# A change to a kernel

A Trainium2 kernel in raw Bass. Each change is traced through the code before it is run; then its result is given, and at the end why.

## The inputs

The reference program's inputs, by name, type and shape:

~~~text
L0_attn_hidden_states: float32 [2, 2048, 128]
L0_attn_Wq: float32 [128, 128]
L0_attn_bq: float32 [128]
L0_attn_Wk: float32 [128, 128]
L0_attn_bk: float32 [128]
L0_attn_Wv: float32 [128, 128]
L0_attn_bv: float32 [128]
L0_attn_Wo: float32 [128, 128]
L0_attn_bo: float32 [128]
L0_attn_Wtq: float32 [2, 128]
L0_attn_btq: float32 [2]
L0_attn_Wfq: float32 [128, 2]
L0_attn_bfq: float32 [128]
L0_ffn_router_w: float32 [16, 128]
L0_ffn_bias: float32 [16]
L0_ffn_gate_w: float32 [16, 128, 128]
L0_ffn_up_w: float32 [16, 128, 128]
L0_ffn_down_w: float32 [16, 128, 128]
L0_ffn_sh_gate_w: float32 [128, 256]
L0_ffn_sh_up_w: float32 [128, 256]
L0_ffn_sh_down_w: float32 [256, 128]
L0_c: float32 [2, 128]
L0_wmod: float32 [128, 768]
~~~

## The kernel

This version passes the check below. Parts that the changes do not touch are left out, as marked.

~~~python
from contextlib import ExitStack
import numpy as np
import concourse.bass as bass
from concourse import mybir
F32 = mybir.dt.float32
BF16 = mybir.dt.bfloat16
F16 = mybir.dt.float16
U32 = mybir.dt.uint32
ALU = mybir.AluOpType
ACT = mybir.ActivationFunctionType
X = mybir.AxisListType.X
P = 128
NB = 2
N = 2048
BLK = N // P
W = 512
CH = N // W
PER = W // P
E = 16
NS = 2
EX = E + NS
GRP = 4
EPG = E // GRP
TOP = 4
SCALE = 2.5
EPS = 1e-5
NEAR = 0.25
WEDGE = 2.4417243e-4
HUGE = float(2.0 ** 90)
HUGER = float(2.0 ** 110)
FEAT = 27
TINY = 1e-30
QK_UP = 16.0
H_UP = 32.0
W_UP = 64.0
G_UP = 32.0
ROWS = 3
PIECE = EX // 2
STEPS = EX * CH
HELD = 4
STATS = 0
NORM = STATS + CH
QUERIES = 9
POSITIONS = 10
FEATURES = 17
SPREAD = 19
VALUES = {21: (0,), 22: (1,), 23: (2,), 24: (3,)}
BASE = 18
PIECES = 25
CHUNKS_ROW = [i // PER + 1 for i in range(BLK)]
CHUNKS_BEFORE = [sum(CHUNKS_ROW[:i]) for i in range(BLK + 1)]
NCH = CHUNKS_BEFORE[BLK]
CHUNKS = [(i, c) for i in range(BLK) for c in range(CHUNKS_ROW[i])]
EXP_AT = {n + CHUNKS_ROW[i]: n for n, (i, c) in enumerate(CHUNKS)}
TURN_AT = {n + CHUNKS_ROW[i] + 1: n for n, (i, c) in enumerate(CHUNKS)}
RISE_AT = {CHUNKS_BEFORE[i - ROWS + 1] + CHUNKS_ROW[i - ROWS]: i for i in range(ROWS, BLK)}
MEASURES_AT = {0: [2]}
for slot, i in RISE_AT.items():
    for c in range(CHUNKS_ROW[i]):
        MEASURES_AT.setdefault(slot + c, []).append(CHUNKS_BEFORE[i] + c)
PRODUCT_AT = {slot + 1: n for slot, n in TURN_AT.items()}
FINISH_AT = {slot + 1: CHUNKS[n][0] for slot, n in PRODUCT_AT.items() if CHUNKS[n][1] == CHUNKS_ROW[CHUNKS[n][0]] - 1}
SLOTS = max(FINISH_AT) + 1
ROOT_AT = {slot: i // PER for slot, i in FINISH_AT.items() if i % PER == PER - 1}
NORM_AT = {slot + 2: g for slot, g in ROOT_AT.items() if g < CH - 1}
SHIFT_AT = {slot + 1: g for slot, g in NORM_AT.items()}
SPLIT_AT = {slot + 1: g for slot, g in SHIFT_AT.items()}
BASE_PARTS = 3
BASE_AT = {first + every * n: (g, n) for g, first, every in ((1, 0, 1), (2, 8, 2), (3, 20, 2)) for n in range(BASE_PARTS)}
THIRD = PIECE // 3
WEIGHTS_AT = {first + n: (1 + lot, n) for lot, first in enumerate((3, 13, 25)) for n in range(3)}
PROJECTIONS = (((0, 5), (4, 3), (5, 7), (1, 5), (6, 7), (2, 5), (7, 7), (3, 5)),
               tuple((m, m % 2) for m in range(2 * CH)))
LATE_PROJECTIONS = {0: (4, 5), 1: (6,), 2: (7,)}
LATE_VALUES = {0: 1, 1: 2, 2: 3}
SINGLE = (0,)
EARLY = (0, (CH - 1) * PER)
LAST = ((CH - 1) * PER, BLK)
ROUTE_PARTS = 6
FINE = 2
POOL_FROM = CHUNKS_BEFORE[14]
LOGITS_AT = max(SPLIT_AT) + 1
ROUTE_AT = {SLOTS - 4 - ROUTE_PARTS + n: n for n in range(ROUTE_PARTS)}
COMB_AT = {SLOTS - CH + 1 + n: n for n in range(CH - 1)}
HELD_WEIGHTS = 3
DOWN_PIECE = PER
DOWN_PIECES = -(-EX // DOWN_PIECE)
DOWN_AT = CHUNKS_BEFORE[BLK] + 1
ADDS = E + 1
LATE_STEPS = 5 + ROUTE_PARTS
SPREAD_PARTS = {6 + 4 * n: n for n in range(FINE * ROUTE_PARTS)}
LATE_END = max(SPREAD_PARTS) + 1
class Chain:
    def __init__(self, engine, semaphore):
        self.engine, self.semaphore, self.n = engine, semaphore, 0
    def step(self, instruction):
        instruction.then_inc(self.semaphore, 1)
        self.n += 1
    def settle(self):
        self.engine.wait_ge(self.semaphore, self.n)
def build(nc, hs, Wq, bq, Wk, bk, Wv, bv, Wo, bo, Wtq, btq, Wfq, bfq, router_w, router_b,
          gate_w, up_w, down_w, sh_gate_w, sh_up_w, sh_down_w, cvec, wmod, out):
    ctx = ExitStack()
    shares = nc.dram_tensor("shares", (E, N), F32, kind="Internal").ap()
    with ctx:
        def sb(name, shape, dt=F32):
            return ctx.enter_context(nc.sbuf_tensor(name, shape, dt))
        def sem(name):
            return ctx.enter_context(nc.semaphore(name))
        bank = [ctx.enter_context(nc.psum_tensor(f"bank{i}", [P, W], F32)) for i in range(8)]
        wv = sb("wv", [P, P])
        wT = sb("wT", [P, 3, P])
        rT = sb("rT", [P, 2, E], F16); colu = sb("colu", [P, 2])
        tqT = sb("tqT", [P, 2])
        wfq = sb("wfq", [P, 2])
        cols = sb("cols", [P, 5])
        btq_bc = sb("btq_bc", [P, 2])
        rb_bc = sb("rb_bc", [P, E])
        sc = sb("sc", [P, NB])
        md = sb("md", [P, 6, NB])
        tcol = sb("tcol", [P, NB, 6]); gsgn = sb("gsgn", [P, 2, NB]); gmag = sb("gmag", [P, 2, NB])
        spread_cols = sb("spread_cols", [P, NB, 6, P])
        terms = spread_cols[:, :, 0:4, :]
        vh = sb("vh", [P, NB, P])
        x3 = sb("x3", [P, 3])
        stage = sb("stage", [P, 2, PIECE, P])
        wg = sb("wg", [P, 2, EX, P], F16); wu = sb("wu", [P, 2, EX, P], F16); wd = sb("wd", [P, EX, P])
        ident = sb("ident", [P, P]); identb = sb("identb", [P, P], BF16)
        minus = sb("minus", [P, P], BF16)
        causal = sb("causal", [P, P], BF16)
        ones = sb("ones", [P, P])
        selx = sb("selx", [FEAT, P], BF16); sely = sb("sely", [FEAT, P], BF16)
        vw = sb("vw", [P, 5])
        x = sb("x", [P, NB * BLK, P])
        hT = sb("hT", [P, N])
        qT = sb("qT", [P, 2, N], F16); kT = sb("kT", [P, 2, N], F16)
        h2 = sb("h2", [P, 2, N], F16)
        v = sb("v", [P, BLK, P])
        xb = sb("xb", [P, N]); yb = sb("yb", [P, N])
        pen = sb("pen", [P, 2, W], BF16); dx = sb("dx", [P, 2, W])
        row = sb("row", [P, ROWS, N])
        diag = row[:, 0, 0:NB * 6 * P].rearrange("p (n d) -> p n d", d=P)
        wm = row[:, 1, 0:6 * P]
        wq, wk, wo = (row[:, 1, k * P:(k + 1) * P] for k in range(6, 9))
        rw, wtq, c2, sc2 = (row[0:m, 2, k * P:(k + 1) * P] for k, m in enumerate((E, 2, NB, NB)))
        wd_high, wd_low = (row[:, k, 0:EX * P // 2].bitcast(F16).rearrange("p (e d) -> p e d", e=EX) for k in (1, 2))
        xn = sb("xn", [P, BLK, P])
        ptr = sb("ptr", [P, 2, W])
        st = sb("st", [P, BLK, 6]); mv = sb("mv", [P, BLK, 2])
        ve = sb("ve", [P, BLK]); rs = sb("rs", [P, BLK]); mneg = sb("mneg", [P, BLK]); nmr = sb("nmr", [P, BLK]); runit = sb("runit", [P, BLK])
        minus_half = sb("minus_half", [P, BLK]); half = sb("half", [P, 1])
        w_up = sb("w_up", [P, 1])
        warm = sb("warm", [P, 1])
        qp = sb("qp", [P, BLK, 2]); qc = sb("qc", [P, BLK, 2]); sq = sb("sq", [P, BLK, 2])
        nrm = sb("nrm", [P, BLK]); unit = sb("unit", [P, BLK, 2])
        part = sb("part", [P, 2]); mean = sb("mean", [P, 2])
        mom = sb("mom", [P, 5, BLK]); mpart = sb("mpart", [P, 5]); msum = sb("msum", [P, 5])
        m2 = sb("m2", [P, 5]); var = sb("var", [P, 1]); sdv = sb("sdv", [P, 1])
        thr = sb("thr", [P, 1])
        quant = sb("quant", [P, BLK, 5])
        rest = sb("rest", [P, BLK, 5])
        parts = sb("parts", [P, 3, BLK, 5], BF16)
        fl = sb("fl", [P, BLK, FEAT], BF16); fr = sb("fr", [P, BLK, FEAT], BF16)
        flT = sb("flT", [FEAT, N], BF16); frT = sb("frT", [FEAT, N], BF16)
        nxi = sb("nxi", [P, BLK]); nyi = sb("nyi", [P, BLK])
        mx = sb("mx", [P, BLK, CH]); nmx = sb("nmx", [P, BLK])
        rsum = sb("rsum", [P, BLK, CH]); rinv = sb("rinv", [P, BLK])
        sig = sb("sig", [P, BLK, E]); score = sb("score", [P, BLK, E])
        pm = sb("pm", [P, BLK, GRP, 2, 2]); ps2 = sb("ps2", [P, BLK, GRP, 2]); ps3 = sb("ps3", [P, BLK, GRP, 2])
        gs = sb("gs", [P, BLK, GRP])
        gcmp = pm[:, :, :, :, :].rearrange("p i g a n -> p i g (a n)")
        geq = sb("geq", [P, BLK, GRP, GRP])
        hits = pm[:, :, :, :, :].rearrange("p i g a n -> p i (g a n)")
        hit = geq[:, :, :, :].rearrange("p i g o -> p i (g o)")
        tri = sb("tri", [P, GRP, GRP])
        grank = sb("grank", [P, BLK, GRP]); gsel = sb("gsel", [P, BLK, GRP])
        best = sb("best", [P, BLK, 8]); bidx = sb("bidx", [P, BLK, 8], U32); bf = sb("bf", [P, BLK, 8])
        iota = sb("iota", [P, E]); iotai = sb("iotai", [P, E], mybir.dt.int32)
        wsum = sb("wsum", [P, BLK]); comb = sb("comb", [P, BLK, E])
        combT = sb("combT", [E, 2, W])
        sg = stage[:, 0, 0:2 * PER, :].rearrange("p (n k) d -> p n (k d)", n=2)
        act_g = stage[:, 1, 0:2 * PER, :].rearrange("p (n k) d -> p n (k d)", n=2)
        sw = sb("sw", [P, 2, W]); hid = sb("hid", [P, 2, W])
        gp = sb("gp", [P, HELD, 2, W], F16)
        wb = gp[:, 0:HELD_WEIGHTS, :, :].rearrange("p r h t -> p r (h t)").bitcast(F32)
        ysb = sb("ysb", [P, W])
        mod_loaded = sem("mod_loaded"); mats_loaded = sem("mats_loaded"); cols_loaded = sem("cols_loaded")
        x_loaded = [sem(f"x_loaded{g}") for g in range(CH)]; next_loaded = sem("next_loaded")
        ident_ready = sem("ident_ready"); consts_ready = sem("consts_ready"); pool_step = sem("pool_step")
        set_pe = sem("set_pe")
        set_act = sem("set_act")
        set_dve = sem("set_dve")
        dve_step = sem("dve_step")
        root_asked = sem("root_asked"); root_ready = sem("root_ready")
        stage_loaded = [sem(f"stage_loaded{n}") for n in range(2)]; stage_used = sem("stage_used")
        high_ready = sem("high_ready")
        mix_high = sem("mix_high"); mix_split = sem("mix_split")
        act_high = sem("act_high"); act_split = sem("act_split")
        norm_ready = sem("norm_ready"); norm_turned = sem("norm_turned"); h_ready = sem("h_ready")
        pos_ready = sem("pos_ready")
        part_ready = sem("part_ready"); part_summed = sem("part_summed")
        q_made = sem("q_made"); q_ready = sem("q_ready")
        unit_ready = sem("unit_ready"); base_ready = sem("base_ready")
        feat_ready = sem("feat_ready"); feat_turned = sem("feat_turned")
        feat_copied = [sem(f"feat_copied{n}") for n in range(2)]
        v_made = sem("v_made"); v_ready = sem("v_ready")
        spread_made = [sem(f"spread_made{n}") for n in range(2)]
        spread_ready = [sem(f"spread_ready{n}") for n in range(2)]
        dist_made = sem("dist_made"); dist_used = sem("dist_used")
        scores_made = sem("scores_made"); scores_masked = sem("scores_masked")
        rise_ready = sem("rise_ready")
        dx_ready = sem("dx_ready")
        measure_ready = sem("measure_ready")
        max_ready = sem("max_ready"); probs_ready = sem("probs_ready")
        probs_turned = sem("probs_turned"); turned_copied = sem("turned_copied")
        turned_used = sem("turned_used"); row_ready = sem("row_ready")
        logits_made = sem("logits_made"); sig_ready = sem("sig_ready")
        comb_ready = sem("comb_ready"); comb_turned = sem("comb_turned"); comb_copied = sem("comb_copied")
        comb_stored = [sem(f"comb_stored{c}") for c in range(CH)]; wd_loaded = sem("wd_loaded"); wd_high_ready = sem("wd_high_ready")
        wd_scaled = sem("wd_scaled"); wd_ready = sem("wd_ready"); cols_spread = sem("cols_spread"); cols_made = sem("cols_made")
        gate_made = sem("gate_made"); up_made = sem("up_made"); down_made = sem("down_made")
        weight_loaded = [sem(f"weight_loaded{n}") for n in range(HELD_WEIGHTS)]
        silu_ready = sem("silu_ready")
        hidden_ready = sem("hidden_ready"); silu_weighted = sem("silu_weighted"); act_ready = sem("act_ready")
        y_copied = sem("y_copied"); y_turned = sem("y_turned")
        expert_added = sem("expert_added"); out_ready = sem("out_ready"); stored = sem("stored")
        block = ctx.enter_context(nc.Block())
        def batch_view(t):
            return t.rearrange("b (n p) d -> p (b n) d", p=P)
        def run(first, inputs, attention, step, late, finish=None):
            first()
            for n in range(SLOTS):
                if finish:
                    finish(0, n)
                attention(0, n)
            for s in range(NB * STEPS + 3):
                b, t = divmod(s, STEPS)
                if finish and b + 1 < NB and 0 <= t - PIECES < SLOTS:
                    finish(b + 1, t - PIECES)
                step(s)
                if b < NB and t < (LATE_STEPS if b + 1 < NB else LATE_END):
                    late(b, t)
                if b + 1 < NB:
                    n = t - PIECES
                    if n < 0:
                        inputs(b + 1, t)
                    if 0 <= n < SLOTS:
                        attention(b + 1, n)
        def ring(b, which, n):
            first, second = ((0, 3), (1, 4), (2, 5), (7, 6))[which]
            return bank[second if behind(b, which) == 2 and n % 2 else first]
        def by_pool(b, m):
            return b > 0 or m >= POOL_FROM
        def pooled(b, m):
            return b * NCH + m - POOL_FROM + 1
        def gate_bank(s):
            return bank[((3, 5) if smooth(s) else (3, 2))[s % 2]]
        def up_bank(s):
            return bank[4 if smooth(s) else (4, 5)[s % 2]]
        def adds_before(d):
            n = d - (NB - 1) * STEPS
            return ADDS * (n // EX) + min(n % EX, E)
        def down_bank(s):
            return bank[6 if smooth(s) else adds_before(s) % 2]
        def down_piece(q):
            lot = slice(q * DOWN_PIECE, min((q + 1) * DOWN_PIECE, EX))
            held = dx[:, q % 2, 0:(lot.stop - lot.start) * P].rearrange("p (e d) -> p e d", d=P)
            return lot, held
        def norm_bank(which, g):
            if which == 0:
                return bank[g % 2]
            return bank[7 if g == CH - 1 else 2]
        def value_bank(b, g):
            return bank[(6 if g else 4) if b == 0 else g % 2]
        def root(b, what, g=0):
            if b == 0:
                return {"norm": 1 + g, "unit": CH + 1, "deviation": CH + 2, "mix": CH + 3 + g}[what]
            return 2 * CH + 2 + {"norm": 1, "unit": 2, "deviation": 3, "mix": 4 + g}[what]
        def xn_block(which, g, k):
            return xn[:, (g if which == 0 else g % 2) * PER + k, :]
        def turned_features(n):
            return (frT, flT)[n // 2][:, (n % 2) * 8 * P:(n % 2 + 1) * 8 * P]
        FEAT_BANK = ((2, 0, 1, 6), (2, 0, 1, 2))
        def spread_bank(b, g):
            return bank[(2, 6)[g % 2] if b == 0 else 2]
        def behind(b, which):
            return 2 if b == 0 and which not in SINGLE else 1
        def smooth(s):
            return s < (NB - 1) * STEPS
        def ends_chunk(s, lag):
            return s >= lag and (s - lag) % EX == EX - 1
# ... lines 292 to 320 left out
            def store_shares(c):
                sp.wait_ge(comb_copied, c + 1)
                sp.dma_start(shares[:, c * W:(c + 1) * W], combT[:, c % 2, :]).then_inc(comb_stored[c], 16)
            def store_result(f):
                if f < (NB - 1) * CH:
                    sp.wait_ge(out_ready, f + 1)
                else:
                    sp.wait_ge(expert_added, ADDS * (f - (NB - 1) * CH + 1))
                sp.dma_start(batch_view(out)[:, f * PER:(f + 1) * PER, :],
                             x[:, f * PER:(f + 1) * PER, :]).then_inc(stored, 16)
# ... lines 331 to 388 left out
            def power(dst, src, exponent, count):
                pool.wait_ge(root_asked, count)
                pool.tensor_tensor(dst, src, exponent, ALU.pow).then_inc(root_ready, 1)
            def norm_root(lot, count):
                pool.wait_ge(root_asked, count)
                chain.step(pool.tensor_tensor(rs[:, lot], ve[:, lot], minus_half[:, lot], ALU.pow)); chain.settle()
                pool.tensor_tensor(nmr[:, lot], mneg[:, lot], rs[:, lot], ALU.mult).then_inc(root_ready, 1)
# ... lines 396 to 417 left out
                def spread(n):
                    return terms[:, b, n:n + 1, :].broadcast_to([P, PER, P])
# ... lines 420 to 431 left out
            def measure(b, m):
                i, c = CHUNKS[m]
                w = min(W, (i + 1) * P - c * W)
                pool.wait_ge(dx_ready, pooled(b, m))
                o = row[:, i % ROWS, c * W:c * W + w]
                pool.tensor_tensor(o, o, dx[:, pooled(b, m) % 2, 0:w], ALU.subtract).then_inc(measure_ready, 1)
            def first():
                for g in range(CH):
                    norm_root(slice(g * PER, (g + 1) * PER), root(0, "norm", g))
                for third in range(3):
                    split(0, third)
                power(runit[:, :], nrm[:, :], minus_half[:, :], root(0, "unit"))
                power(sdv[:, :], var[:, :], half[:, :], root(0, "deviation"))
                pool.wait_ge(feat_ready, 1)
                for part_of in range(BASE_PARTS):
                    base(0, 0, part_of)
# ... lines 448 to 460 left out
            def attention(b, n):
                for m in MEASURES_AT.get(n, ()):
                    if by_pool(b, m):
                        measure(b, m)
                if n in ROOT_AT:
                    lot = slice(ROOT_AT[n] * PER, (ROOT_AT[n] + 1) * PER)
                    norm_root(lot, root(b, "mix", ROOT_AT[n]))
                if n in BASE_AT:
                    base(b, *BASE_AT[n])
                if b == 0 and n in WEIGHTS_AT:
                    split(*WEIGHTS_AT[n])
            def weigh(s):
                e = s % EX
                n = E * (s // EX) + e
                if e >= E:
                    return
                pool.wait_ge(hidden_ready, s + 1)
                pool.wait_ge(weight_loaded[n % HELD_WEIGHTS], 16 * (n // HELD_WEIGHTS + 1))
                if s >= 2:
                    pool.wait_ge(act_ready, s - 1)
                pool.tensor_tensor(sw[:, s % 2, :], hid[:, s % 2, :], wb[:, n % HELD_WEIGHTS, :], ALU.mult)\
                    .then_inc(silu_weighted, 1)
            def step(s):
                if s == 0:
                    weigh(0)
                if smooth(s + 1):
                    weigh(s + 1)
                n = s - (NB - 1) * STEPS
                if 0 <= n < STEPS:
                    pool.wait_ge(act_high, n + 1)
                    if n >= HELD:
                        pool.wait_ge(down_made, s - HELD + 1)
                    pool.tensor_tensor(gp[:, n % HELD, 1, :], act_g[:, s % 2, :], gp[:, n % HELD, 0, :], ALU.subtract)\
                        .then_inc(act_split, 1)
            def late(b, t):
                pass
            run(first, inputs, attention, step, late)
        @block.scalar
        def _(act):
# ... lines 500 to 505 left out
            def shift(b, which, g):
                act.wait_ge(norm_turned, 2 * CH * b + which * CH + g + 1)
                src = norm_bank(which, g)
                act.activation(hT[:, g * W:(g + 1) * W], src[:, :], ACT.Identity,
                               bias=md[:, 3 * which, b:b + 1], scale=md[:, 3 * which + 1, b:b + 1])\
                   .then_inc(h_ready, 1)
            def layer_norm(b, which, g):
                act.wait_ge(root_ready, root(b, ("norm", "mix")[which], g))
                if which or b:
                    act.wait_ge(norm_turned, 2 * CH * b + which * CH + g - 1)
                for k in range(PER):
                    i = g * PER + k
                    act.activation(xn_block(which, g, k), x[:, b * BLK + i, :], ACT.Identity,
                                   bias=nmr[:, i:i + 1], scale=rs[:, i:i + 1]).then_inc(norm_ready, 1)
# ... lines 520 to 532 left out
            def mixture_input(b, g):
                shift(b, 1, g)
                act.wait_ge(h_ready, 2 * CH * b + CH + g + 1)
                if b:
                    act.wait_ge(up_made, STEPS * (b - 1) + EX * (g + 1))
                lot = slice(g * W, (g + 1) * W)
                act.mul(h2[:, 0, lot], hT[:, lot], H_UP).then_inc(mix_high, 1)
            def project_high(b, p):
                m, at = PROJECTIONS[b][p]
                act.wait_ge(q_made, 2 * CH * b + p + 1)
                act.activation((qT, kT)[m // CH][:, 0, m % CH * W:(m % CH + 1) * W], bank[at][:, :],
                               ACT.Identity, bias=colu[:, m // CH:m // CH + 1]).then_inc(high_ready, 1)
            def value(b, g):
                act.wait_ge(v_made, CH * b + g + 1)
                act.copy(v[:, g * PER:(g + 1) * PER, :], value_bank(b, g)[:, :]).then_inc(v_ready, 1)
            def copy_features(b, n):
                act.wait_ge(feat_turned, 4 * b + n + 1)
                act.copy(turned_features(n), bank[FEAT_BANK[b][n]][0:FEAT, :].bitcast(BF16))\
                   .then_inc(feat_copied[0], 1)
            def copy_spread(b, g):
                act.wait_ge(spread_made[1], CH * b + g + 1)
                act.copy(yb[:, g * W:(g + 1) * W], bank[g % 2][:, :]).then_inc(spread_ready[1], 1)
            def first_rises(b):
                for m in range(2):
                    act.wait_ge(spread_ready[m], CH * (b + 1))
                for m in range(2):
                    rise(b, m)
# ... lines 560 to 600 left out
            def attention(b, n):
# ... lines 602 to 622 left out
                if n in NORM_AT:
                    layer_norm(b, 1, NORM_AT[n])
                if n in SHIFT_AT:
                    mixture_input(b, SHIFT_AT[n])
                if n == LOGITS_AT:
                    sigmoid(b, EARLY, bank[2], 0)
# ... lines 629 to 634 left out
            def sigmoid(b, lot, src, n):
                act.wait_ge(logits_made, 2 * b + n + 1)
                act.activation(sig[:, lot[0]:lot[1], :], src[:, 0:(lot[1] - lot[0]) * E], ACT.Tanh,
                               scale=0.5 / (H_UP * W_UP)).then_inc(sig_ready, 1)
            def late(b, t):
                if t == 0:
                    layer_norm(b, 1, CH - 1)
                if t == 1:
                    mixture_input(b, CH - 1)
                if t == 3:
                    sigmoid(b, LAST, bank[7], 1)
            def silu(s):
                act.wait_ge(gate_made, s + 1)
                if s >= 2:
                    if smooth(s - 2):
                        act.wait_ge(hidden_ready, s - 1)
                    else:
                        act.wait_ge(act_ready, s - 1)
                func, half_of = (ACT.Tanh, 0.5) if smooth(s) else (ACT.Silu, 1.0)
                act.activation(sg[:, s % 2, :], gate_bank(s)[:, :], func, scale=half_of / (H_UP * W_UP))\
                   .then_inc(silu_ready, 1)
# ... lines 656 to 678 left out
        def _(pe):
# ... lines 680 to 683 left out
            def modulation(js, dst):
                for n, j in enumerate(js):
                    last = mm(dst[:, NB * n:NB * (n + 1)], wm[:, j * P:(j + 1) * P], sc[:, :], start=True, stop=True)
                return last
            pe.wait_ge(mod_loaded, 32)
            pe.wait_ge(set_dve, 1)
            modulation((0, 1), bank[5]).then_inc(set_pe, 1)
            modulation((2, 3, 4, 5), bank[7])
            def pair(out_bank, weights, data, start=True, stop=True):
                mm(out_bank, weights[0], data[0], start=start, stop=False)
                mm(out_bank, weights[0], data[1], start=False, stop=False)
                return mm(out_bank, weights[1], data[0], start=False, stop=stop)
            def turn_norm(b, which, g):
                if which == 0 and g >= 2:
                    pe.wait_ge(h_ready, 2 * CH * b + g - 1)
                pe.wait_ge(norm_ready, 2 * BLK * b + which * BLK + (g + 1) * PER)
                dst = norm_bank(which, g)
                for k in range(PER):
                    last = pe.transpose(dst[:, k * P:(k + 1) * P], xn_block(which, g, k), ident[:, :])
                last.then_inc(norm_turned, 1)
            def token_positions(b, g):
                pe.wait_ge(h_ready, 2 * CH * b + g + 1)
                for i in range(g * PER, (g + 1) * PER):
                    last = mm(bank[2][:, 2 * i:2 * i + 2], hT[:, i * P:(i + 1) * P], tqT[:, :],
                              start=True, stop=True)
                if g == CH - 1:
                    last.then_inc(pos_ready, 1)
            def sum_parts(b, n):
                pe.wait_ge(part_ready, 2 * b + n + 1)
                src = (part, mpart)[n]
                mm(bank[2][:, 0:src.shape[1]], ones[:, :], src[:, :], start=True, stop=True).then_inc(part_summed, 1)
            def project(b, p):
                m, at = PROJECTIONS[b][p]
                before = [k for k in range(p) if PROJECTIONS[b][k][1] == at]
                if before:
                    pe.wait_ge(q_ready, 2 * CH * b + before[-1] + 1)
                mm(bank[at][:, :], wT[:, m // CH, :], hT[:, m % CH * W:(m % CH + 1) * W],
                   start=True, stop=True).then_inc(q_made, 1)
            def value(b, g):
                if g >= 2:
                    pe.wait_ge(v_ready, CH * b + g - (1 if b else 0))
                for j, i in enumerate(range(g * PER, (g + 1) * PER)):
                    last = mm(value_bank(b, g)[:, j * P:(j + 1) * P], hT[:, i * P:(i + 1) * P], vh[:, b, :],
                              start=True, stop=True)
                last.then_inc(v_made, 1)
            def turn_features(b, n):
                for j in range(8):
                    last = pe.transpose(bank[FEAT_BANK[b][n]][0:FEAT, :].bitcast(BF16)[:, j * P:(j + 1) * P],
                                        (fr, fl)[n // 2][:, (n % 2) * 8 + j, :], identb[:, :])
                last.then_inc(feat_turned, 1)
            def spread(b, g):
                lot = frT[:, g * W:(g + 1) * W]
                if g >= 2:
                    pe.wait_ge(spread_ready[1], CH * b + g - 1)
                mm(bank[g % 2][:, :], sely[:, :], lot, start=True, stop=True).then_inc(spread_made[1], 1)
                back = 2 if b == 0 else 1
                if g >= back:
                    pe.wait_ge(spread_ready[0], CH * b + g - back + 1)
                mm(spread_bank(b, g)[:, :], selx[:, :], lot, start=True, stop=True).then_inc(spread_made[0], 1)
            def spread_columns(n, at):
                mm(bank[at][:, :], ones[:, :], diag[:, n * PER:(n + 1) * PER, :].rearrange("p n d -> p (n d)"),
                   start=True, stop=True).then_inc(cols_made, 1)
            def turn_weights_in():
                pe.wait_ge(mats_loaded, 16 * 6)
                pe.transpose(bank[3][:, 0:2], wtq[:, :], ident[0:2, 0:2])
                for n, w in enumerate((wq, wk, wo)):
                    pe.transpose(bank[6][:, n * P:(n + 1) * P], w[:, :], ident[:, :])
                pe.transpose(bank[3][:, 2:2 + E], rw[:, :], ident[0:E, 0:E]).then_inc(set_pe, 1)
            def first():
                turn_norm(0, 0, 0)
                turn_weights_in()
                turn_norm(0, 0, 1)
                pe.wait_ge(set_dve, 3)
                mm(bank[4][:, 0:P], wv[:, :], wT[:, 2, :], start=True, stop=True)
                mm(bank[4][:, P:P + 1], wT[:, 2, :], cols[:, 2:3], start=True, stop=True).then_inc(set_pe, 1)
                token_positions(0, 0)
                turn_norm(0, 0, 2)
                token_positions(0, 1)
                turn_norm(0, 0, 3)
                token_positions(0, 2)
                token_positions(0, 3)
                pe.wait_ge(consts_ready, 1)
                sum_parts(0, 0)
                sum_parts(0, 1)
                pe.wait_ge(set_dve, 4)
                spread_columns(0, 7)
                spread_columns(1, 3)
                spread_columns(2, 6)
                project(0, 0)
                pe.wait_ge(cols_spread, 2)
                project(0, 1)
                pe.wait_ge(feat_ready, 1)
                for n in range(4):
                    if n == 3:
                        pe.wait_ge(cols_spread, 3)
                    turn_features(0, n)
                project(0, 2)
                for m in range(2):
                    pe.wait_ge(feat_copied[m], 2)
                spread(0, 0)
                spread(0, 1)
                project(0, 3)
                pe.wait_ge(set_dve, 5)
                value(0, 0)
                spread(0, 2)
                spread(0, 3)
            def inputs(b, k):
                if NORM < k <= NORM + CH:
                    turn_norm(b, 0, k - NORM - 1)
                if NORM + 2 <= k < NORM + 2 + CH:
                    token_positions(b, k - NORM - 2)
                if k == POSITIONS + 1:
                    sum_parts(b, 0)
                if k == POSITIONS + 3:
                    sum_parts(b, 1)
                if QUERIES <= k < QUERIES + 2 * CH:
                    project(b, k - QUERIES)
                if k in VALUES:
                    if VALUES[k][0] == 0:
                        pe.wait_ge(spread_ready[1], CH * (b + 1))
                    for g in VALUES[k]:
                        value(b, g)
                if k in (FEATURES, FEATURES + 1):
                    pe.wait_ge(feat_ready, b + 1)
                    for n in (2 * (k - FEATURES), 2 * (k - FEATURES) + 1):
                        if n == 1:
                            pe.wait_ge(q_ready, 2 * CH * b + 2 * CH - 1)
                        if n == 2:
                            pe.wait_ge(q_ready, 2 * CH * (b + 1))
                        if n == 3:
                            pe.wait_ge(feat_copied[0], 2 * b + 1)
                        turn_features(b, n)
                if k in (SPREAD, SPREAD + 1):
                    for m in range(2):
                        pe.wait_ge(feat_copied[m], 2 * (b + 1))
                    for g in (2 * (k - SPREAD), 2 * (k - SPREAD) + 1):
                        spread(b, g)
            def attention(b, n):
                if n == 0:
                    pe.wait_ge(spread_ready[0], CH * (b + 1))
                    pe.wait_ge(spread_ready[1], CH * (b + 1))
                    if b:
                        pe.wait_ge(v_ready, CH * (b + 1))
                if n == 1 and b == 0:
                    pe.wait_ge(v_ready, 1)
                if n < NCH and b == 0 and CHUNKS[n][1] == 0 and CHUNKS[n][0] % PER == 0:
                    pe.wait_ge(q_ready, 2 * (CHUNKS[n][0] // PER + 1))
                if n < NCH:
                    i, c = CHUNKS[n]
                    w = min(W, (i + 1) * P - c * W)
                    if n >= behind(b, 1):
                        pe.wait_ge(dist_used, NCH * b + n - behind(b, 1) + 1)
                    d = ring(b, 1, n)
                    diag = c == CHUNKS_ROW[i] - 1
                    last = mm(d[:, 0:w], flT[:, i * P:(i + 1) * P], frT[:, c * W:c * W + w], start=True, stop=not diag)
                    if diag:
                        last = mm(d[:, w - P:w], minus[:, :], causal[:, :], start=False, stop=True)
                    last.then_inc(dist_made, 1)
                    if n >= behind(b, 0):
                        pe.wait_ge(scores_masked, NCH * b + n - behind(b, 0) + 1)
                    pair(ring(b, 0, n)[:, 0:w], [qT[:, h, i * P:(i + 1) * P] for h in range(2)],
                         [kT[:, h, c * W:c * W + w] for h in range(2)]).then_inc(scores_made, 1)
                if b == 0 and n in LATE_PROJECTIONS:
                    for p in LATE_PROJECTIONS[n]:
                        project(b, p)
                    value(b, LATE_VALUES[n])
                if n in TURN_AT:
                    m = TURN_AT[n]
                    i, g = CHUNKS[m]
                    if b == 0 and m == 1:
                        pe.wait_ge(q_ready, 2 * CH)
                    pe.wait_ge(probs_ready, NCH * b + m + 1)
                    if m >= behind(b, 2):
                        pe.wait_ge(turned_copied, NCH * b + m - behind(b, 2) + 1)
                    norms, combs = sum(at < n for at in SHIFT_AT), sum(at < n for at in COMB_AT)
                    if norms:
                        pe.wait_ge(h_ready, 2 * CH * b + CH + norms)
                    if n > LOGITS_AT:
                        pe.wait_ge(sig_ready, 2 * b + 1)
                    if combs and b == 0:
                        pe.wait_ge(comb_copied, combs)
                    for k in range(min(PER, i + 1 - g * PER)):
                        j = g * PER + k
                        last = pe.transpose(ring(b, 2, m)[:, k * P:(k + 1) * P],
                                            row[:, i % ROWS, j * P:(j + 1) * P], ident[:, :])
                    last.then_inc(probs_turned, 1)
                if n in PRODUCT_AT:
                    m = PRODUCT_AT[n]
                    i, g = CHUNKS[m]
                    pe.wait_ge(turned_copied, NCH * b + m + 1)
                    if i == 0 and b:
                        pe.wait_ge(comb_copied, CH)
                    if m == 1 and b == 0:
                        pe.wait_ge(v_ready, CH)
                    if g == 0 and i >= behind(b, 3):
                        pe.wait_ge(row_ready, BLK * b + i - behind(b, 3) + 1)
                    for k in range(min(PER, i + 1 - g * PER)):
                        j = g * PER + k
                        last = mm(ring(b, 3, i)[:, 0:P], ptr[:, m % 2, k * P:(k + 1) * P], v[:, j, :],
                                  start=(j == 0), stop=(j == i))
                    last.then_inc(turned_used, 1)
                if n in SHIFT_AT or n == LOGITS_AT or (n in COMB_AT and b == 0):
                    turned = sum(at <= n for at in TURN_AT)
                    if b == 0 and n in SHIFT_AT and (turned - 1) % 2:
                        turned -= 1
                    pe.wait_ge(turned_copied, NCH * b + turned)
                if n in SHIFT_AT:
                    turn_norm(b, 1, SHIFT_AT[n])
                if n == LOGITS_AT:
                    logits(b, EARLY, bank[2])
                if n in COMB_AT and b == 0:
                    if COMB_AT[n] == 0:
                        pe.wait_ge(comb_ready, 1)
                    else:
                        pe.wait_ge(comb_copied, COMB_AT[n])
                    turn_weights(COMB_AT[n], bank[2])
            def logits(b, lot, dst):
                pe.wait_ge(mix_split, CH * b + lot[1] // PER)
                for i in range(*lot):
                    last = pair(dst[:, (i - lot[0]) * E:(i - lot[0] + 1) * E],
                                [h2[:, h, i * P:(i + 1) * P] for h in range(2)], [rT[:, h, :] for h in range(2)])
                last.then_inc(logits_made, 1)
            def turn_weights(c, dst):
                for k in range(PER):
                    last = pe.transpose(dst[0:E, k * P:(k + 1) * P], comb[:, c * PER + k, :], ident[:, :])
                last.then_inc(comb_turned, 1)
            def late(b, t):
                if t == 1:
                    pe.wait_ge(row_ready, BLK * (b + 1))
                    turn_norm(b, 1, CH - 1)
                if t == 3:
                    logits(b, LAST, bank[7])
                if t == LATE_STEPS - 1 and b == 0:
                    pe.wait_ge(comb_ready, 2)
                    turn_weights(CH - 1, bank[7])
            def step(s):
                b, e, c = s // STEPS, s % EX, s // EX % CH
                data = [h2[:, h, c * W:(c + 1) * W] for h in range(2)]
                if s == 0:
                    pe.wait_ge(scores_masked, NCH)
                    pe.wait_ge(turned_copied, NCH)
                    pe.wait_ge(row_ready, BLK)
                    pe.wait_ge(stage_used, 4)
                    pe.wait_ge(wd_loaded, 32)
                def gate(s):
                    e, c = s % EX, s // EX % CH
                    if e == 0 and c in (0, CH - 1):
                        pe.wait_ge(mix_split, CH * (s // STEPS) + (CH if c else CH - 1))
                    if s == (NB - 1) * STEPS + 1:
                        pe.wait_ge(turned_copied, NB * NCH)
                    elif s >= 2 and smooth(s - 2):
                        pe.wait_ge(hidden_ready, s - 1)
                    elif s >= 2:
                        pe.wait_ge(silu_ready, s - 1)
                    pair(gate_bank(s)[:, :], [wg[:, h, e, :] for h in range(2)],
                         [h2[:, h, c * W:(c + 1) * W] for h in range(2)]).then_inc(gate_made, 1)
                if s == 0:
                    gate(0)
                if s + 1 < NB * STEPS:
                    gate(s + 1)
                def up():
                    if s and smooth(s - 1):
                        pe.wait_ge(act_ready, s)
                    elif s and smooth(s - 2):
                        pe.wait_ge(hidden_ready, s - 1)
                    elif s:
                        pe.wait_ge(act_ready, s - 1)
                    pair(up_bank(s)[:, :], [wu[:, h, e, :] for h in range(2)], data).then_inc(up_made, 1)
                if ends_chunk(s, 3) and smooth(s - 3):
                    f = (s - 3) // EX
                    pe.wait_ge(y_copied, f + 1)
                    for k in range(PER):
                        last = pe.transpose(bank[6][:, k * P:(k + 1) * P], ysb[:, k * P:(k + 1) * P], ident[:, :])
                    last.then_inc(y_turned, 1)
                    if s < NB * STEPS:
                        up()
                if s >= 2 and smooth(s - 2):
                    d = s - 2
                    pe.wait_ge(act_ready, d + 1)
                    if d % EX == 0 and d:
                        pe.wait_ge(out_ready, d // EX)
                    mm(bank[6][:, :], wd[:, d % EX, :], act_g[:, d % 2, :], start=(d % EX == 0),
                       stop=(d % EX == EX - 1)).then_inc(down_made, 1)
                if not smooth(s - 3):
                    d = s - 3
                    n = d - (NB - 1) * STEPS
                    pe.wait_ge(act_split, n + 1)
                    if n == 0:
                        pe.wait_ge(wd_ready, DOWN_PIECES)
                        pe.wait_ge(scores_masked, NB * NCH)
                        pe.wait_ge(dist_used, NB * NCH)
                    if d % EX != E:
                        if adds_before(d) >= 2:
                            pe.wait_ge(expert_added, adds_before(d) - 1)
                        both = (d - 1, d) if d % EX > E else (d,)
                        for k in range(PER):
                            for at in both:
                                last = pair(down_bank(d)[:, k * P:(k + 1) * P],
                                            [gp[:, (at - (NB - 1) * STEPS) % HELD, h, k * P:(k + 1) * P] for h in range(2)],
                                            [half_of[:, at % EX, :] for half_of in (wd_high, wd_low)],
                                            start=at == both[0], stop=at == d)
                        last.then_inc(down_made, len(both))
                if s < NB * STEPS and not (ends_chunk(s, 3) and smooth(s - 3)):
                    up()
            run(first, inputs, attention, step, late)
        @block.vector
        def _(dve):
            chain = Chain(dve, dve_step)
            step, settle = chain.step, chain.settle
            def ask_root(lot, answered):
                settle()
                if answered:
                    dve.wait_ge(root_ready, answered)
                step(dve.tensor_scalar(mneg[:, lot], mv[:, lot, 0], -1.0, None, ALU.mult)); settle()
                dve.tensor_scalar(ve[:, lot], mv[:, lot, 1], EPS, None, ALU.add).then_inc(root_asked, 1)
            def input_stats(b, g):
                if b == 0:
                    dve.wait_ge(x_loaded[g], 16)
                elif g == 0:
                    dve.wait_ge(next_loaded, 16)
                blocks = range(g * PER, (g + 1) * PER)
                for i in blocks:
                    step(dve.bn_stats(st[:, i, :], x[:, b * BLK + i, :]))
                settle()
                for i in blocks:
                    step(dve.bn_aggr(mv[:, i, :], st[:, i, :]))
                if b == 0:
                    ask_root(slice(blocks.start, blocks.stop), 0)
                elif g == CH - 1:
                    ask_root(slice(0, BLK), root(b, "norm") - 1)
            def modulation_columns():
                dve.wait_ge(set_pe, 1)
                step(dve.tensor_copy(sc[:, :], bank[7][:, 0:NB])); settle()
                dve.sem_inc(set_dve, 1)
            def norm_columns():
                dve.wait_ge(set_pe, 2)
                step(dve.tensor_copy(md[:, 0:2, :], bank[5][:, 0:2 * NB])); settle()
                step(dve.tensor_scalar(md[:, 1, :], md[:, 1, :], 1.0, None, ALU.add)); settle()
                dve.sem_inc(set_dve, 1)
            def weights():
                dve.wait_ge(set_pe, 3)
                dve.wait_ge(cols_loaded, 16 * 8)
                step(dve.tensor_copy(tqT[:, :], bank[3][:, 0:2]))
                step(dve.tensor_copy(wT[:, 2, :], bank[6][:, 2 * P:3 * P]))
                step(dve.tensor_scalar(wT[:, 0:2, :], bank[6][:, 0:2 * P], QK_UP, None, ALU.mult))
                step(dve.tensor_scalar(colu[:, :], cols[:, 0:2], QK_UP, None, ALU.mult))
                step(dve.tensor_scalar(rT[:, 0, :], bank[3][:, 2:2 + E], W_UP, None, ALU.mult))
                settle()
                step(dve.scalar_tensor_tensor(out=rT[:, 1, :], in0=bank[3][:, 2:2 + E], scalar=W_UP, in1=rT[:, 0, :],
                                              op0=ALU.mult, op1=ALU.subtract))
                settle()
                dve.sem_inc(set_dve, 1)
            def gates_and_terms():
                dve.wait_ge(set_pe, 4)
                step(dve.tensor_copy(md[:, 2:6, :], bank[7][:, 0:4 * NB]))
                step(dve.tensor_scalar(x3[:, 0:2], wfq[:, :], 0.1, None, ALU.mult))
                step(dve.scalar_tensor_tensor(out=x3[:, 2:3], in0=cols[:, 4:5], scalar=0.1, in1=cols[:, 3:4],
                                              op0=ALU.mult, op1=ALU.add))
                settle()
                raw = md[:, :, :].rearrange("p (h j) b -> p h j b", h=2)[:, :, 2, :]
                step(dve.tensor_scalar(gsgn[:, :, :], raw, 0.0, 2.0, ALU.is_ge, ALU.mult))
                step(dve.tensor_scalar(gmag[:, :, :], raw, -1.0, None, ALU.mult))
                step(dve.tensor_tensor(x3[:, 2:3], bank[4][:, P:P + 1], x3[:, 2:3], ALU.add))
                step(dve.tensor_scalar(md[:, 4, :], md[:, 4, :], 1.0, None, ALU.add))
                settle()
                step(dve.tensor_tensor(gmag[:, :, :], gmag[:, :, :], raw, ALU.max)); settle()
                step(dve.tensor_scalar(gmag[:, :, :], gmag[:, :, :], NEAR, None, ALU.max)); settle()
                step(dve.scalar_tensor_tensor(out=tcol[:, :, 4:6].rearrange("p b h -> p h b"), in0=gsgn[:, :, :],
                                              scalar=-1.0, in1=gmag[:, :, :], op0=ALU.add, op1=ALU.mult))
                settle()
                gate = tcol[:, :, 4]
                for n in range(2):
                    step(dve.tensor_scalar(tcol[:, :, n], gate, x3[:, n:n + 1], None, ALU.mult))
                step(dve.scalar_tensor_tensor(out=tcol[:, :, 2], in0=md[:, 0, :], scalar=x3[:, 2:3], in1=gate,
                                              op0=ALU.add, op1=ALU.mult))
                step(dve.tensor_tensor(tcol[:, :, 3], md[:, 1, :], gate, ALU.mult))
                settle()
                columns = tcol[:, :, :].rearrange("p b n -> p (b n)")
                dve.wait_ge(ident_ready, 1)
                for n in range(3):
                    lot = slice(n * PER, (n + 1) * PER)
                    step(dve.tensor_tensor(diag[:, lot, :], ident[:, :].unsqueeze(1).broadcast_to([P, PER, P]),
                                           columns[:, lot].unsqueeze(2).broadcast_to([P, PER, P]), ALU.mult))
                settle()
                dve.sem_inc(set_dve, 1)
            def value_weights():
                dve.wait_ge(cols_spread, 3)
                for b in range(NB):
                    step(dve.tensor_tensor(vh[:, b, :], bank[4][:, 0:P], spread_cols[:, b, 4, :], ALU.mult))
                settle()
                dve.sem_inc(set_dve, 1)
            def stats(b, i):
                step(dve.bn_stats(st[:, i, :], x[:, b * BLK + i, :])); settle()
                step(dve.bn_aggr(mv[:, i, :], st[:, i, :]))
            def positions(b):
                dve.wait_ge(pos_ready, b + 1)
                step(dve.tensor_tensor(qp[:, :, :], bank[2][:, 0:2 * BLK].rearrange("p (i k) -> p i k", k=2),
                                       btq_bc[:, :].unsqueeze(1).broadcast_to([P, BLK, 2]), ALU.add))
                settle()
                dve.tensor_reduce(part[:, :], qp[:, :, :].rearrange("p i k -> p k i"), X, ALU.add)\
                   .then_inc(part_ready, 1)
                step(dve.tensor_tensor(sq[:, :, :], qp[:, :, :], qp[:, :, :], ALU.mult)); settle()
                step(dve.tensor_tensor(nrm[:, :], sq[:, :, 0], sq[:, :, 1], ALU.add)); settle()
                dve.tensor_scalar(nrm[:, :], nrm[:, :], 1e-24, None, ALU.max).then_inc(root_asked, 1)
# ... lines 1088 to 1114 left out
            def unit_positions(b):
                dve.wait_ge(root_ready, root(b, "unit"))
                if b:
                    dve.wait_ge(base_ready, CH * b)
                dve.tensor_tensor(unit[:, :, :], qp[:, :, :], runit[:, :].unsqueeze(2).broadcast_to([P, BLK, 2]),
                                  ALU.mult).then_inc(unit_ready, 1)
            def threshold(b):
                dve.wait_ge(root_ready, root(b, "deviation"))
                step(dve.tensor_scalar(sdv[:, :], sdv[:, :], 1.25, None, ALU.mult)); settle()
                step(dve.scalar_tensor_tensor(out=thr[:, :], in0=msum[:, 3:4], scalar=2.0 / N, in1=sdv[:, :],
                                              op0=ALU.mult, op1=ALU.add))
                settle()
                step(dve.tensor_scalar(quant[:, :, 4], quant[:, :, 3], thr[:, 0:1], None, ALU.add)); settle()
                step(dve.tensor_copy(parts[:, 0, :, :], quant[:, :, :])); settle()
                step(dve.tensor_tensor(rest[:, :, :], quant[:, :, :], parts[:, 0, :, :], ALU.subtract)); settle()
                step(dve.tensor_copy(parts[:, 1, :, :], rest[:, :, :])); settle()
                step(dve.tensor_tensor(rest[:, :, :], rest[:, :, :], parts[:, 1, :, :], ALU.subtract)); settle()
                step(dve.tensor_copy(parts[:, 2, :, :], rest[:, :, :])); settle()
            def features():
                def by_part(a):
                    return parts[:, :, :, a].rearrange("p s i -> p i s")
# ... lines 1136 to 1147 left out
            def project_low(b, p):
                m, at = PROJECTIONS[b][p]
                q, n, lot = (qT, kT)[m // CH], m // CH, slice(m % CH * W, (m % CH + 1) * W)
                dve.wait_ge(high_ready, 2 * CH * b + p + 1)
                dve.scalar_tensor_tensor(out=q[:, 1, lot], in0=bank[at][:, :], scalar=colu[:, n:n + 1],
                                         in1=q[:, 0, lot], op0=ALU.add, op1=ALU.subtract)\
                   .then_inc(q_ready, 1)
            def copy_features(b, n):
                dve.wait_ge(feat_turned, 4 * b + n + 1)
                dve.tensor_copy(turned_features(n), bank[FEAT_BANK[b][n]][0:FEAT, :].bitcast(BF16))\
                   .then_inc(feat_copied[1], 1)
            def copy_spread(b, g):
                dve.wait_ge(spread_made[0], CH * b + g + 1)
                dve.tensor_copy(xb[:, g * W:(g + 1) * W], spread_bank(b, g)[:, :])\
                   .then_inc(spread_ready[0], 1)
# ... lines 1163 to 1210 left out
            def split_input(b, g):
                lot = slice(g * W, (g + 1) * W)
                dve.wait_ge(mix_high, CH * b + g + 1)
                dve.scalar_tensor_tensor(out=h2[:, 1, lot], in0=hT[:, lot], scalar=H_UP, in1=h2[:, 0, lot],
                                         op0=ALU.mult, op1=ALU.subtract).then_inc(mix_split, 1)
            def finish(b, n):
                if n in FINISH_AT:
                    i = FINISH_AT[n]
                    dve.wait_ge(probs_ready, NCH * b + CHUNKS_BEFORE[i + 1])
                    step(dve.tensor_reduce(rinv[:, i:i + 1], rsum[:, i, 0:CHUNKS_ROW[i]], X, ALU.add)); settle()
                    step(dve.reciprocal(rinv[:, i:i + 1], rinv[:, i:i + 1])); settle()
                    dve.wait_ge(turned_used, NCH * b + CHUNKS_BEFORE[i + 1])
                    dve.wait_ge(base_ready, CH * b + i // PER + 1)
                    own = x[:, b * BLK + i, :]
                    dve.scalar_tensor_tensor(out=own, in0=ring(b, 3, i)[:, 0:P], scalar=rinv[:, i:i + 1],
                                             in1=own, op0=ALU.mult, op1=ALU.add).then_inc(row_ready, 1)
            def attention(b, n):
                if n < NCH:
                    i, c = CHUNKS[n]
                    L = (i + 1) * P
# ... lines 1231 to 1286 left out
            def late(b, t):
                if t == 2:
                    split_input(b, CH - 1)
                if 4 <= t < LATE_STEPS - 1 and b + 1 < NB:
                    for n in range(FINE):
                        routing(b, LAST, FINE * (t - 4) + n)
                if t in SPREAD_PARTS and b + 1 == NB:
                    routing(b, LAST, SPREAD_PARTS[t])
                if t == LATE_STEPS - 1 and b == 0:
                    copy_weights(CH - 1, bank[7])
            def copy_weights(c, src):
                dve.wait_ge(comb_turned, c + 1)
                if c >= 2:
                    dve.wait_ge(comb_stored[c - 2], 16)
                dve.tensor_copy(combT[:, c % 2, :], src[0:E, :]).then_inc(comb_copied, 1)
# ... lines 1302 to 1374 left out
            def hidden(s):
                dve.wait_ge(silu_ready, s + 1)
                if s >= 2 and (s - 2) % EX < E:
                    dve.wait_ge(silu_weighted, E * ((s - 2) // EX) + (s - 2) % EX + 1)
                elif s >= 2:
                    dve.wait_ge(act_ready, s - 1)
                dve.scalar_tensor_tensor(out=hid[:, s % 2, :], in0=sg[:, s % 2, :], scalar=1.0, in1=gate_bank(s)[:, :],
                                         op0=ALU.add, op1=ALU.mult).then_inc(hidden_ready, 1)
            def output(f):
                dve.wait_ge(y_turned, f + 1)
                o = x[:, f * PER:(f + 1) * PER, :]
                dve.tensor_tensor(o, o, bank[6][:, :].rearrange("p (k d) -> p k d", d=P), ALU.add).then_inc(out_ready, 1)
# ... lines 1387 to 1438 left out
_INS = ["L0_attn_hidden_states", "L0_attn_Wq", "L0_attn_bq", "L0_attn_Wk", "L0_attn_bk", "L0_attn_Wv",
# ... lines 1440 to 1442 left out
def kernel(**inputs):
# ... lines 1444 to 1447 left out
    for name in _INS:
        a = np.ascontiguousarray(inputs[name])
        arrays[f"in_{name}"] = a
        args.append(nc.dram_tensor(f"in_{name}", a.shape, mybir.dt.from_np(a.dtype), kind="ExternalInput").ap())
    args.append(nc.dram_tensor("out_x", (NB, N, P), F32, kind="ExternalOutput").ap())
# ... lines 1453 to 1456 left out
~~~

## The check

Each version is built for the chip and then run in the instruction-level simulator with its race detector on. The run must end, and the outputs must be finite and agree with the reference within bounds. A version can fail by a data race, a semaphore race, a deadlock, NaN or inf, wrong values, a read of memory that it has not written, or a refusal by the build. The simulator fills memory that was never written with NaN and refuses most reads of bytes that still belong to an earlier tile. The race detector takes semaphore waits and drains, with what follows from them, as order. Queue order serves between TensorE's matmuls and transposes, except in the row-tile case below; on another engine it does not order a compute instruction's write after an earlier compute instruction's read, whatever the distance. It also counts as data races, when nothing orders them, two engines on one PSUM bank and 32-partition quadrant, reads included; two matmuls from different row tiles of one tiling mode into one bank and quadrant; and two Pool instructions in which different Q7 cores both read or both write the same 16 partitions, the cores being counted from each operand's start partition. A wait on an engine's compute instruction covers its earlier compute instructions. Most reads of SBUF or PSUM bytes last written under another tensor's name are refused, padding included.

## Change 1, to the kernel above

~~~diff
--- before.py
+++ after.py
@@ -73,7 +73,7 @@
                tuple((m, m % 2) for m in range(2 * CH)))
 LATE_PROJECTIONS = {0: (4, 5), 1: (6,), 2: (7,)}
 LATE_VALUES = {0: 1, 1: 2, 2: 3}
-SINGLE = (0,)
+SINGLE = (1, 2)
 EARLY = (0, (CH - 1) * PER)
 LAST = ((CH - 1) * PER, BLK)
 ROUTE_PARTS = 6
@@ -884,7 +884,7 @@
                     last.then_inc(turned_used, 1)
                 if n in SHIFT_AT or n == LOGITS_AT or (n in COMB_AT and b == 0):
                     turned = sum(at <= n for at in TURN_AT)
-                    if b == 0 and n in SHIFT_AT and (turned - 1) % 2:
+                    if behind(b, 2) == 2 and n in SHIFT_AT and (turned - 1) % 2:
                         turned -= 1
                     pe.wait_ge(turned_copied, NCH * b + turned)
                 if n in SHIFT_AT:
~~~

### Trace

1. Inventory. Hunk 1: `SINGLE = (0,)` becomes `(1, 2)`; through `behind` and `ring` this alters, for batch 0, scores (which 0), distances (1) and turned probabilities (2). Hunk 2: the `turned -= 1` guard in PE `attention` now tests `behind(b, 2) == 2`; it touches the `turned_copied` count before `turn_norm` into bank 2. No shapes or tensors change.

2. Rings by hand, b = 0. Scores move from bank 0 alone to 0, 3, 0, 3. Distances move from 1, 4 to bank 1 alone. Turned blocks move from 2, 5 to bank 2 alone. Products stay on 7, 6. For b = 1 `behind` is 1 throughout, as before.

3. Is bank 3 free when scores n=1 enters it? Its last earlier write is `project(0, 1)`, entry (4, 3). At n=0 PE waits `q_ready` for 2*(0+1) = 2. `project_low` increments `q_ready` after waiting `high_ready` p+1, so both the ACT and DVE reads of p=1 are over. The late projections 4 to 7 use banks 7 and 5, and the late values bank 6. Bank 3 is free.

4. Score reuse: n=2 into bank 0 waits `scores_masked` 2-2+1 = 1, chunk 0; n=3 into bank 3 waits 2, chunk 1; n=39 into bank 3 waits 38, chunk 37. Each names the previous occupant. Matmul and reader cannot share a bank there, provided the unseen reader takes its bank from `ring`, as `finish` visibly does.

5. Distances: n=1 waits `dist_used` 1, n=20 waits 20, n=39 waits 39, so bank 1 is always drained first. Could this stall? Between distance n and n+1 PE issues only slot n's work. Previously scores n+1 already waited for chunk n to be masked, with only distance n+1 ahead of it. Batch 1 runs the same one-deep wait. The consumer lines of DVE and ACT attention are left out; nothing printed closes a cycle.

6. Turned blocks: m=1 waits `turned_copied` 1, m=20 waits 20, m=39 waits 39. Bank 2 was last used by spread g=2, and n=0 waits `spread_ready[0]` for CH. The product of m=0 is in slot 3, after turn m=1 in that slot; of the copies, turn 1 needs only copy 0, which has no earlier product to wait on. `ptr` remains two deep.

7. Bank 2 is shared with norms, logits and weights. With `behind(0, 2)` = 1 the guard is false, so before `turn_norm` PE waits for every turn issued so far, this slot's included. Under the old condition an odd last turn, now also in bank 2, would have been left uncovered; the second hunk closes that. After it, every turn waits `h_ready` 2*CH*b+CH+norms, and past `LOGITS_AT` also `sig_ready`, without regard to parity.

8. Could the fuller wait deadlock ACT, whose `mixture_input` in that slot waits `norm_turned`? At LOGITS_AT batch 0 already waited for the full count with `sigmoid` in the same slot, and batch 1 does so at every SHIFT slot. Those waits completed, so the copy does not follow the slot's `mixture_input` there; batch 0's copy lines are left out.

9. Leaving batch 0: gate(0) writes bank 3 after `scores_masked` NCH, covering chunk 39 there. Bank 5's last user is p=7, covered by `q_ready` 2*CH at m==1. Bank 4's last is value(0, 0), covered by `v_ready`. Distance 39 now ends in bank 1 instead of 4; `turn_norm(1, 0, 1)` follows step 0, whose waits formerly had to protect distance 39 in bank 4 from up(0). The same waits precede it.

10. Does the deeper score ring loosen some transitive order? Distance n used to follow PE's wait that chunk n-2 was masked; now PE's `scores_masked` waits before it reach only chunk n-3. If the writer of `pen[:, n % 2]` leaned on `dist_made` alone, its overwrite of chunk n-2's data would rest on what PE's `dist_used` wait covers. Those lines are left out. The visible double buffers carry waits of their own: `hidden` waits `silu_weighted`, `silu` waits `hidden_ready` although `gate_made` already implies it, `copy_weights` waits `comb_stored`. The suspicion stays possible but unsupported by print.

11. Weighing. All printed bank hand-overs close. The riskiest new access is scores in bank 3, closed by `q_ready` 2 and then `scores_masked`; next is norms in bank 2, closed by the revised count. The remaining risk is a data race on an unseen two-deep buffer. The forecast is a pass.

Verdict before the run: it passes the check (chance of passing: 77 in 100).

### Result

The version passed the check.

## Why change 1 passed

A near version failed with a data race:

~~~text
PsumBankConflict: PSUM bank conflict (core 0): PE WRITE(bank2) and the earlier Activation READ(bank2) both use PSUM bank 2, partitions 0-31, and nothing orders them: the earlier instruction is Activation instruction #80 and engine PE is only synchronized with Activation instructions through #79.
Prior Instruction I-1236 : ACT TensorCopy wait:S[turned_used]>=6 out=[dt.float32@ptr_set+512:[[1024, 128], [1, 256]]] in=[dt.float32@bank2_set:[[512, 128], [1, 256]]]  update:S[turned_copied]++1
[cut]
~~~

From that version to this one:

~~~diff
--- before.py
+++ after.py
@@ -885,5 +885,5 @@
                 if n in SHIFT_AT or n == LOGITS_AT or (n in COMB_AT and b == 0):
                     turned = sum(at <= n for at in TURN_AT)
-                    if b == 0 and n in SHIFT_AT and (turned - 1) % 2:
+                    if behind(b, 2) == 2 and n in SHIFT_AT and (turned - 1) % 2:
                         turned -= 1
                     pe.wait_ge(turned_copied, NCH * b + turned)
~~~

The riskiest place is bank 2 in batch 0's PE `attention`. `SINGLE = (1, 2)` puts every turned block there, and `turn_norm(0, 1, g)` writes the same bank at SHIFT slots 10, 19 and 32. At those slots `turned` is 8, 16 and 28, so the last turn is m = 7, 15 or 27, always odd. Before, odd turns went to bank 5 and could be skipped. Now `behind(0, 2)` is 1, the guard is false, and PE waits for the full count.

The near version kept `b == 0`, so slot 10 waited for only 7 copies. The message names the eighth: `turned_used` >= 6 is m = 7's wait, `ptr_set+512` is the odd half, and 256 columns are the two blocks of row 5's second chunk. The PE write is likely `turn_norm(0, 1, 0)`, since the message is cut before naming it. "only synchronized with Activation instructions through #79" is that one missing copy.

The deciding rule is that two engines on one bank and quadrant need an order, reads included; the message and the skill page on PSUM both state it. The chip outcome is not run.

The trace in hindsight. The forecast was right. Step 7 decided it: an odd last turn "now also in bank 2" would be uncovered under the old guard, and the revised guard waits for the full count. It gave no slot numbers; they are 10, 19 and 32, with counts 8, 16 and 28. One aside in step 10 goes beyond the printed lines: `gate(s)` waits `hidden_ready` s - 1 for s = 2 to 72, but `gate(73)` waits `turned_copied` instead, so there the printed lines do not show that `gate_made` implies `hidden_ready`. Steps 4, 5, 8 and 10 rested partly on left-out consumer lines. For the simulated run, the pass settles the deadlock doubts of steps 5 and 8 and the `pen` doubt of step 10; it does not show which unseen line orders `pen`.

To carry over. When a ring of PSUM banks is narrowed to one bank, recheck each wait that skipped the newest entry because it used to sit in the other bank, and count which entry is last at every slot where that wait is issued.
